# A change to a kernel

A Trainium2 kernel in raw Bass. Each change is traced through the code before it is run; then its result is given, and at the end why.

## The inputs

The reference program's inputs, by name, type and shape:

~~~text
x: float32 [16, 56, 128]
ctx_1024: float32 [16, 1500, 128]
mask_BxS2_bk0: bool [16, 1500]
mask_BxS_bk0: bool [16, 56]
g_xattn: float32 [2]
g_ffn: float32 [2]
L0_xattn_Wq: float32 [128, 1024]
L0_xattn_Wkv: float32 [128, 2048]
L0_xattn_Wout: float32 [1024, 128]
L0_xattn_bout: float32 [128]
L0_ffn_input_ids: int32 [2, 64]
L0_ffn_gate_w: float32 [16, 128]
L0_ffn_gate_b: float32 [16]
L0_ffn_w13: float32 [16, 128, 128]
L0_ffn_w2: float32 [16, 128, 64]
L0_ffn_w13_s: float32 [128, 128]
L0_ffn_w2_s: float32 [128, 64]
L1_xattn_Wq: float32 [128, 128]
L1_xattn_Wk: float32 [128, 128]
L1_xattn_Wv: float32 [128, 128]
L1_xattn_gru_wih: float32 [384, 128]
L1_xattn_gru_whh: float32 [384, 128]
L1_xattn_gru_bih: float32 [384]
L1_xattn_gru_bhh: float32 [384]
L1_xattn_slot_norm_w: float32 [128]
L1_xattn_input_norm_w: float32 [128]
L1_ffn_gate_w: float32 [128, 32]
L1_ffn_gate_b: float32 [32]
L1_ffn_w1: float32 [32, 128, 512]
L1_ffn_b1: float32 [32, 512]
L1_ffn_w2: float32 [32, 512, 128]
L1_ffn_b2: float32 [32, 128]
~~~

## The kernel

This version passes the check below. Parts that the changes do not touch are left out, as marked.

~~~python
from contextlib import ExitStack
import concourse.bass as bass
from concourse import mybir
F32 = mybir.dt.float32
BF16 = mybir.dt.bfloat16
I32 = mybir.dt.int32
U32 = mybir.dt.uint32
U8 = mybir.dt.uint8
ALU = mybir.AluOpType
ACT = mybir.ActivationFunctionType
AX = mybir.AxisListType
B, S, D, M = 16, 56, 128, 1500
T = B * S
HALF = T // 2
NT = T // 128
H, DH = 16, 64
QT = 128 // H
TILES = S // QT
BT = B * TILES
KB, KN = 4, M // 4
KP, KC = 125, 3
ITEMS = BT * KB
BIG = 1e30
NOTHING = BT
UNUSED = BT + 1
KEY_BUFS = 4
E0, F0, TOP0, ROUTE = 16, 64, 4, 2.5
PAIRS = E0 // 2
PARTS = 96
CP, CC = 125, 12
GB = 8
GROUPS = B // GB
QB = GB // 2
QS = QB * S
ITERS = 3
HB = 2 * QB
CH = CC // 2
PHASES = 2 * ITERS
KW = 129
WIDE = 96
E1, F1, TOP1, CAP = 32, 512, 2, 68
FC = F1 // 128
SLOTS = E1 * CAP
ST = SLOTS // 128
YC = (ST + 3) // 4
TRASH = SLOTS
EARLY = 8
def build_program(nc, t):
    with ExitStack() as ctx:
        def sb(name, shape, dt=F32):
            return ctx.enter_context(nc.sbuf_tensor(name, shape, dt))
        def sem(name):
            return ctx.enter_context(nc.semaphore(name))
# ... lines 54 to 56 left out
        ident = sb("ident", [128, 128])
        before = sb("before", [128, 128])
# ... lines 59 to 71 left out
        G = folded[:, 0:H * 128].rearrange("p (h j) -> p h j", h=H)
        MO = folded[:, H * 128:].rearrange("p (h j) -> p h j", h=H)
        MS = sb("MS", [128, 128])
# ... lines 75 to 95 left out
        item_n = sb("item_n", [1, 1], I32)
        m_run = sb("m_run", [128, 1])
        l_run = sb("l_run", [128, 1])
        l_inv = sb("l_inv", [128, 1])
        m_before = sb("m_before", [128, 2])
        m_block = sb("m_block", [128, 2])
        m_minus = sb("m_minus", [128, 2])
        rescale = sb("rescale", [128, 2])
        l_block = sb("l_block", [128, 2])
        gate_bout = sb("gate_bout", [128, 1])
        gw0 = sb("gw0", [128, E0])
        gb0 = sb("gb0", [128, E0])
# ... lines 108 to 149 left out
        early_w = sb("early_w", [128, EARLY, 2 * F1])
        region = sb("region", [128, 24 * 2 * F1])
        work = sb("work", [128, 4 * CC * S + 7 * HALF])
        used = {"region": 0, "work": 0, "early": 0}
        early = early_w[:, :, :].rearrange("p e c -> p (e c)")
        def carve(n, where="region"):
            tile = {"region": region, "work": work, "early": early}[where]
            used[where] += n
            assert used[where] <= tile.shape[1]
            return tile[:, used[where] - n:used[where]]
        tilesT = carve(H * (T + 2 * QT)).rearrange("p (h s) -> p h s", h=H)
        wqT, wkT, wvT, wo = (carve(H // 2 * 128).rearrange("p (h i) -> p h i", i=128) for _ in range(4))
        msq2 = carve(2 * CC * 128)
        msq = [msq2[:, k * CC * 128:(k + 1) * CC * 128] for k in range(2)]
        zero = msq2[:, 0:SLOTS]
        padd6 = carve(CC // 2 * 128)
        padd = [carve(CC // 4 * 128, "work") for _ in range(2)]
        item_bt = carve(ITEMS + 2).bitcast(I32)
        item_blk = carve(ITEMS + 2).bitcast(I32)
        item_dst = carve(ITEMS + 2).bitcast(I32)
        mctx = [carve(CC * 128, "early") for _ in range(KEY_BUFS)]
        hot_r = [carve(ITEMS // 2, "early").bitcast(BF16) for _ in range(KB)]
        iota_r = carve(ITEMS, "early")
        km8 = carve(376, "early").bitcast(U8)
        key_sel = carve(B * B, "early")[:CP, :].rearrange("p (b j) -> p b j", b=B)
        keep_d = carve(BT * QT, "work")
        not_first = carve(ITEMS + 1, "work")
        first_neg = carve(ITEMS + 1, "work")
        mask_row = [carve(96, "work").bitcast(U8) for _ in range(2)]
        mask_b = [carve(188, "work").bitcast(BF16) for _ in range(2)]
        Qk = [carve(128, "work") for _ in range(2)]
        P = carve(KN, "work")
        PT = carve(KC * 128, "work").rearrange("p (c r) -> p c r", c=KC)
        acc = carve(128, "work")
        On = carve(128, "work")
        ictx = [carve(KC * 128, w).rearrange("p (c d) -> p c d", c=KC) for w in ("region", "work")]
        ictxT = [carve(KN, "work") for _ in range(2)]
        used["early"] = 0
        w13 = carve(2 * E0 * F0, "early").rearrange("p (g n) -> p g n", g=2)
        w2p = carve(PAIRS * 128, "early").rearrange("p (e d) -> p e d", e=PAIRS)
        pair_sel = carve(PAIRS * 64, "early").bitcast(BF16).rearrange("p (e d) -> p e d", e=PAIRS)
# ... lines 191 to 198 left out
        A = [carve(CC * S, "work").rearrange("p (c s) -> p c s", c=CC) for _ in range(2)]
# ... lines 200 to 217 left out
        ps = ctx.enter_context(nc.psum_tensor("ps", [128, 8, 512], F32))
        ld_x = sem("ld_x")
# ... lines 220 to 223 left out
        ld_itemT = [sem(f"ld_itemT{k}") for k in range(2)]
        ld_item = [sem(f"ld_item{k}") for k in range(2)]
# ... lines 226 to 235 left out
        const = sem("const")
# ... lines 237 to 261 left out
        qa_ev = sem("qa_ev")
# ... lines 263 to 267 left out
        items_ok = sem("items_ok")
        q_tile = sem("q_tile")
        s_mm = sem("s_mm")
# ... lines 271 to 274 left out
        p_exp = sem("p_exp")
        pt_mm = sem("pt_mm")
        pt_ev = sem("pt_ev")
        o_mm = sem("o_mm")
# ... lines 279 to 358 left out
        def half(h):
            return slice(h * HALF, (h + 1) * HALF)
        def bcast(ap, n):
            return ap.unsqueeze(len(ap.shape)).to_broadcast([*ap.shape, n])
        def over_tiles(ap):
            return ap.unsqueeze(1).to_broadcast([ap.shape[0], NT, ap.shape[1]])
        def phases(eng, phase):
            for g in range(GROUPS):
                phase(g, 0, g * PHASES)
                with eng.Fori(0, ITERS - 1) as it:
                    for w in (1, 2):
                        phase(g, w, eng.snap(it * 2 + (g * PHASES + w)))
                phase(g, PHASES - 1, g * PHASES + PHASES - 1)
        def quad(g, k):
            return slice((g * 2 + k) * QS, (g * 2 + k + 1) * QS)
        def slot_rows_after(c):
            return (min((c + 1) * 512, SLOTS) - 1) // (4 * CAP) * 4 + 3
        def loads_next(g, w):
            return w == 0 or (w == PHASES - 1 and g + 1 < GROUPS)
        def prepares(g, w):
            return w < PHASES - 1 or g + 1 < GROUPS
        @block.sync
        def _(sp):
            sp.dma_start(xT[:, :], t["xT"]).then_inc(ld_x, 16)
            ctx_b = t["ctx"].rearrange("b (p c) d -> b p (c d)", p=CP)
            def load_batch(dst, b, done):
                for p0, p1 in ((0, 112), (112, CP)):
                    sp.dma_start(dst[p0:p1, :], ctx_b[bass.ds(b, 1), p0:p1, :].rearrange("a p c -> (a p) c")).then_inc(done, 16)
            load_batch(mctx[0], 0, ld_mctx[0])
            for dst, name in ((wqT, "wqT"), (wkT, "wkT")):
# ... lines 389 to 407 left out
            with sp.Fori(1, B // KEY_BUFS) as i:
                for k in range(KEY_BUFS):
                    sp.wait_ge(key_sq, i * KEY_BUFS + (k - KEY_BUFS + 1))
                    sp.wait_ge(key_add, i * KEY_BUFS + (k - KEY_BUFS + 1))
                    load_batch(mctx[k], i * KEY_BUFS + k, ld_mctx[k])
            sp.wait_ge(items_ok, 1)
            n = sp.value_load(item_n[0:1, 0:1], min_val=1, max_val=ITEMS)
            def load_item(j, k, values=True):
                blk = sp.value_load(item_blk[0:1, bass.ds(j, 1)], min_val=0, max_val=B * KB - 1)
                sp.wait_ge(s_mm, j + 1)
                sp.dma_start(ictxT[k], t["ctxT_blk"][bass.ds(blk, 1), :, :].rearrange("a p c -> (a p) c")).then_inc(ld_itemT[k], 16)
                sp.dma_start(mask_row[k][0:1, 0:KN], t["kv_blk"][bass.ds(blk, 1), :]).then_inc(ld_itemT[k], 16)
                if not values:
                    return
                sp.wait_ge(o_mm, j + 1)
                sp.dma_start(ictx[k][:KP, :, :], t["ctx_blk"][bass.ds(blk, 1), :, :].rearrange("a (p c) d -> (a p) c d", c=KC)).then_inc(ld_item[k], 16)
            with sp.Fori(0, (n + 1) // 2) as i:
                for k in range(2):
                    load_item(sp.snap(i * 2 + k), k)
            load_item(sp.snap((n + 1) // 2 * 2), 0, values=False)
            sp.wait_ge(y_mm, 2)
            for g in range(GROUPS):
                for s in range(GB):
# ... lines 431 to 450 left out
        def _(gp):
# ... lines 452 to 456 left out
            gp.memset(key_sel[:, :, :], 0.0).then_inc(const, 1)
            gp.memset(ident[:, :], 0.0).then_inc(const, 1)
            gp.wait_ge(const, 7)
            gp.affine_select(out=ident[:, :], in_=ident[:, :], compare_op=ALU.not_equal, fill=1.0, base=0,
# ... lines 461 to 473 left out
            gp.iota(trash[:, :, :], pattern=[[NT * 128, TOP1], [128, NT]], base=TRASH, channel_multiplier=1,
                    allow_small_or_imprecise_dtypes=True).then_inc(const, 1)
            gp.memset(item_bt[0:1, :], NOTHING).then_inc(const, 1)
            gp.memset(item_blk[0:1, :], 0).then_inc(const, 1)
            gp.memset(item_dst[0:1, :], UNUSED).then_inc(const, 1)
            gp.memset(not_first, 0.0).then_inc(const, 1)
            gp.memset(first_neg, 0.0).then_inc(const, 1)
            gp.memset(acc, 0.0).then_inc(const, 1)
            gp.memset(On, 0.0).then_inc(const, 1)
            gp.memset(m_run[:, :], 0.0).then_inc(const, 1)
            gp.memset(l_run[:, :], 1.0).then_inc(const, 1)
            gp.memset(zero, 0.0).then_inc(const, 1)
            gp.memset(tilesT[:, :, T:T + 2 * QT], 0.0).then_inc(const, 1)
            gp.wait_ge(const, CONSTS - 1)
            gp.tensor_copy(before_b[:, :], before[:, :]).then_inc(const, 1)
            gp.wait_ge(const, CONSTS)
            gp.dma_start(xe_dram[0:SLOTS, :].rearrange("(p n) d -> p (n d)", p=128), zero).then_inc(st_zero, 16)
            with gp.Fori(0, B // KEY_BUFS) as i:
# ... lines 492 to 500 left out
            gp.wait_ge(plan_list, 1)
            gp.dma_start(w13, t["w13"]).then_inc(ld_ffn0, 16)
            gp.dma_start(w2p, t["w2p"]).then_inc(ld_ffn0, 16)
            gp.tensor_copy(ident_b, ident[:, :]).then_inc(pair_ok, 1)
            gp.memset(parts, 0.0).then_inc(pair_ok, 1)
            gp.memset(pair_sel, 0.0).then_inc(pair_ok, 1)
            gp.wait_ge(pair_ok, 3)
            for r in range(0, PARTS, 32):
                rows = pair_sel[r:r + E0].rearrange("p e (a i) -> p e a i", a=2)
                gp.affine_select(out=rows, in_=rows, compare_op=ALU.not_equal, fill=1.0, base=0,
                                 pattern=[[-2, PAIRS], [-1, 2], [0, F0]], channel_multiplier=1).then_inc(pair_ok, 1)
            gp.wait_ge(pair_ok, 6)
            gp.wait_ge(items_ok, 1)
            gp.wait_ge(qa_ev, 2 * H)
            n = gp.value_load(item_n[0:1, 0:1], min_val=1, max_val=ITEMS)
            def item_queries(j, k, loads):
                bt = gp.value_load(item_bt[0:1, bass.ds(j, 1)], min_val=0, max_val=BT)
                gp.wait_ge(ld_itemT[k], loads)
                gp.wait_ge(s_mm, j + 1)
                gp.tensor_copy(Qk[k].rearrange("p (h q) -> p h q", h=H), tilesT[:, :, bass.ds(bt * QT, QT)])
                gp.tensor_scalar(mask_b[k][0:1, 0:KN], mask_row[k][0:1, 0:KN], -1.0, BIG, ALU.add, ALU.mult).then_inc(q_tile, 1)
            item_queries(0, 0, 32)
            with gp.Fori(0, (n + 1) // 2) as i:
                item_queries(gp.snap(i * 2 + 1), 1, i * 32 + 32)
                item_queries(gp.snap(i * 2 + 2), 0, i * 32 + 64)
            gp.wait_ge(y_mm, 2)
            gp.memset(qT_all, 0.0).then_inc(q_pad, 1)
            gp.wait_ge(rk_sd, 1)
            def key_rms(g):
                for s in range(GB):
                    if g:
                        gp.wait_ge(u_mm, (g * PHASES - 2) * QB + s + 1)
                    gp.tensor_copy(keys[:, s, :, 128:KW], rms[:, g * GB + s, :].unsqueeze(2)).then_inc(key_col, 1)
            def slot_squares(u, k):
                gp.wait_ge(sl_ok, u + 1)
                gp.tensor_tensor(sq1, slots_x[:, k, :], slots_x[:, k, :], ALU.mult).then_inc(q_sq, 1)
# ... lines 537 to 540 left out
            def phase(g, w, u):
                if prepares(g, w):
                    slot_squares(u + 1, 1 - w % 2)
                if w == PHASES - 1 and g + 1 < GROUPS:
                    key_rms(g + 1)
# ... lines 546 to 557 left out
            for k in range(TOP1):
                for j in range(NT):
                    gp.indirect_dma_start(yg[:, k, j * 128:(j + 1) * 128], None, ys_dram,
                                          bass.IndirectOffsetOnAxis(ap=gidx[:, k, j:j + 1].bitcast(U32), axis=0)).then_inc(ld_yg, 16)
        @block.scalar
        def _(act):
            def ln(k):
                for h in range(2):
                    act.wait_ge(ln_cent, 2 * k + h + 1)
                    act.activation(sq[:, half(h)], cen[:, half(h)], ACT.Square).then_inc(ln_sq, 1)
                for h in range(2):
                    act.wait_ge(ln_var, 2 * k + h + 1)
                    act.activation(rstd[:, half(h)], ps[:, 2 + h, 0:HALF], ACT.Sqrt, bias=eps_ln[:, :]).then_inc(ln_sd, 1)
            act.wait_ge(const, CONSTS)
            ln(0)
            act.wait_ge(st_zero, 16)
            def squares(i, k, b):
                act.wait_ge(ld_mctx[k], i * 32 + 32)
                act.wait_ge(key_ss, b + 1)
                act.activation(msq[k % 2][:CP, :], mctx[k][:CP, :], ACT.Square).then_inc(key_sq, 1)
# ... lines 578 to 584 left out
            def head_queries(b):
                for h in range(2):
                    act.wait_ge(qa_mm, b * 2 + (h + 1))
                    act.copy(tilesT[:, bass.ds(b, 1), half(h)], ps[:, h, 0:HALF].unsqueeze(1)).then_inc(qa_ev, 1)
            with act.Fori(0, B // KEY_BUFS - 1) as i:
                for k in range(KEY_BUFS):
# ... lines 591 to 597 left out
            act.activation(gates[:, :], gates_in[:, :], ACT.Tanh).then_inc(gates_ok, 1)
            def probabilities(j, k):
                act.wait_ge(m_neg, j + 1)
                act.activation(rescale[:, k:k + 1], m_before[:, k:k + 1], ACT.Exp, bias=m_minus[:, k:k + 1])
                act.activation(P, ps[:, k, 0:KN], ACT.Exp, bias=m_minus[:, k:k + 1],
                               accum_out=l_block[:, k:k + 1]).then_inc(p_exp, 1)
            def keep_result(j):
                dst = act.value_load(item_dst[0:1, bass.ds(j, 1)], min_val=0, max_val=UNUSED)
                act.wait_ge(ot_mm, j + 1)
                act.copy(tilesT[:, :, bass.ds(dst * QT, QT)], ps[:, 4, 0:128].rearrange("p (h q) -> p h q", h=H)).then_inc(ot_ev, 1)
            act.wait_ge(items_ok, 1)
            n = act.value_load(item_n[0:1, 0:1], min_val=1, max_val=ITEMS)
            probabilities(0, 0)
            with act.Fori(0, (n + 1) // 2) as i:
                for k in range(2):
                    j = act.snap(i * 2 + k)
                    act.wait_ge(pt_mm, j + 1)
                    act.wait_ge(o_mm, j + 2)
                    act.copy(PT[:KP].rearrange("p c r -> p (c r)"), ps[:KP, 2, 0:KC * 128]).then_inc(pt_ev, 1)
                    probabilities(j + 1, 1 - k)
                    keep_result(j)
            keep_result(act.snap((n + 1) // 2 * 2))
            act.wait_ge(key_ss, B + 2)
            act.activation(rms[:, :, :], sumsq[:, :, :], ACT.Sqrt, bias=eps_rms[:CP, :], scale=1.0 / D).then_inc(rk_sd, 1)
            ln(1)
            act.wait_ge(lg0_mm, 1)
# ... lines 624 to 634 left out
            def exponentials(g, k, u, m):
                (s, h), a, b = divmod(m, 2), m // 2 % 2, g * GB + k * QB + m // 2
                act.wait_ge(a_neg, u * HB + (m + 1))
                if not isinstance(u, int) or u * QB + s >= 2:
                    act.wait_ge(u_mm, u * QB + (s - 1))
                for c in range(CH):
                    q = h * CH + c
                    i = act.activation(A[a][:CP, q, :], ps[:CP, 2 + 2 * a + h, c * S:(c + 1) * S], ACT.Exp,
                                       bias=nb[:, a, q:q + 1], scale=rkey[:, b, q:q + 1], accum_out=sm[:, a, q:q + 1])
                i.then_inc(a_exp, 1)
            def gates_of(v):
                act.wait_ge(gate_mm, v + 1)
                act.activation(rt, ps[:, 0, 0:QS], ACT.Tanh, bias=hb[:, 0:1], scale=0.5).then_inc(gru_t, 1)
                act.activation(zt, ps[:, 0, QS:2 * QS], ACT.Tanh, bias=hb[:, 1:2], scale=0.5).then_inc(gru_t, 1)
                act.wait_ge(gru_v, v * 2 + 2)
                act.activation(nt, tmp, ACT.Tanh, bias=bih[:, 2:3]).then_inc(gru_n, 1)
            def slot_rms(u):
                act.wait_ge(q_var, u + 1)
                act.activation(rstd1, ps[:, 0, 0:QS], ACT.Sqrt, bias=eps_rms[:, :]).then_inc(q_sd, 1)
            slot_rms(0)
            exponentials(0, 0, 0, 0)
            exponentials(0, 0, 0, 1)
            def phase(g, w, u):
                k = w % 2
                for m in range(HB):
                    if m + 2 < HB:
                        exponentials(g, k, u, m + 2)
                    elif prepares(g, w):
                        exponentials(g + w // (PHASES - 1), 1 - k, u + 1, m + 2 - HB)
                    if m == 0 and (g, w) != (0, 0):
                        gates_of(u - 1)
                    if m == 2 and prepares(g, w):
                        slot_rms(u + 1)
# ... lines 668 to 670 left out
            act.wait_ge(rt1, 3)
            act.activation(pr, lg, ACT.Exp).then_inc(rt1_exp, 1)
            for c in range(4):
                act.wait_ge(tok_mm, c + 1)
# ... lines 675 to 681 left out
            def slot_rows(c):
                j0, j1 = 4 * c, min(4 * c + 4, ST)
                act.wait_ge(yt_mm, c + 1)
                act.copy(ysr[:, j0:j1, :].rearrange("p n d -> p (n d)"), ps[:, 6 + c % 2, 0:(j1 - j0) * 128]).then_inc(yt_ev, 1)
# ... lines 686 to 697 left out
        def _(v):
            def ln(k):
                for h in range(2):
                    v.wait_ge(ln_mean, 2 * k + h + 1)
                    v.tensor_tensor(cen[:, half(h)], xT[:, half(h)], ps[:, h, 0:HALF], ALU.subtract).then_inc(ln_cent, 1)
                for h in range(2):
                    v.wait_ge(ln_sd, 2 * k + h + 1)
                    v.reciprocal(rstd[:, half(h)], rstd[:, half(h)]).then_inc(ln_rec, 1)
                for h in range(2):
                    v.wait_ge(ln_rec, 2 * k + h + 1)
                    v.tensor_tensor(xln[:, half(h)], cen[:, half(h)], rstd[:, half(h)], ALU.mult).then_inc(ln_out, 1)
            def chain(signal):
                count = [0]
                def step(ins, wait=True):
                    count[0] += 1
                    ins.then_inc(signal, 1)
                    if wait:
                        v.wait_ge(signal, count[0])
                step.count = count
                return step
            v.wait_ge(const, CONSTS)
            v.wait_ge(ld_x, 16)
            ln(0)
            v.sem_inc(key_ss, 2)
            v.sem_inc(key_sum, 2)
            v.sem_inc(key_add3, 1)
            v.sem_inc(s_mm, 2)
            v.sem_inc(o_mm, 2)
            v.sem_inc(on_ok, 1)
            v.sem_inc(ot_ev, 1)
            def key_squares(b, k):
                v.wait_ge(key_sq, b + 1)
                v.tensor_reduce(sumsq[:, bass.ds(b, 1), :], msq[k][:CP, :].rearrange("p (a c d) -> p a c d", a=1, d=D),
                                AX.X, ALU.add).then_inc(key_ss, 1)
            for b in range(2):
# ... lines 733 to 755 left out
            for b in range(KB):
                step(v.tensor_scalar(lists_w[:, b, 1:2], btidx[:, :], float(KB), float(b), ALU.mult, ALU.add), wait=False)
                step(v.tensor_copy(first_w[:, b, :], firstc[:, b:b + 1].to_broadcast([BT, 128])), wait=False)
            step(v.scalar_tensor_tensor(btidx[:, :], btidx[:, :], float(TILES), bidx[:, :], ALU.mult, ALU.add))
            for b in range(KB):
                step(v.tensor_scalar(lists_w[:, b, 0:1], btidx[:, :], -float(NOTHING), None, ALU.add), wait=False)
                step(v.tensor_scalar(lists_w[:, b, 2:3], btidx[:, :], -float(UNUSED), lastc[:, b:b + 1], ALU.add, ALU.mult))
            assert step.count[0] == PLAN_LISTS
# ... lines 764 to 770 left out
            v.tensor_tensor(keep_d[:BT, :].rearrange("p (b t q) -> p t b q", t=TILES, q=QT),
                            bcast(ident[:BT, 0:BT].rearrange("p (t b) -> p t b", t=TILES), QT),
                            keepq[:, :].unsqueeze(1).unsqueeze(1).to_broadcast([BT, TILES, B, QT]), ALU.mult).then_inc(plan_hot, 1)
            key_squares(6, 0)
            v.wait_ge(fold_ev, 8)
# ... lines 776 to 783 left out
            step(v.tensor_scalar(first_neg[:, 0:ITEMS], ps[:, 6, 0:ITEMS], -BIG, None, ALU.mult))
            v.tensor_scalar(item_n[:, :], ps[0:1, 2, 1:2], 1.0, None, ALU.max).then_inc(items_ok, 1)
            key_squares(9, 1)
            with v.Fori(5, B // 2) as i:
# ... lines 788 to 790 left out
            v.tensor_reduce(mean_rows[:, :], ps[:B, 3, 0:CC // 4 * 128].rearrange("p (c d) -> p d c", d=D), AX.X, ALU.add).then_inc(mean_ev, 1)
            def block_maximum(j, k):
                v.wait_ge(s_mm, j + 3)
                v.scalar_tensor_tensor(m_before[:, k:k + 1], m_run[:, :], not_first[:, bass.ds(j, 1)],
                                       first_neg[:, bass.ds(j, 1)], ALU.mult, ALU.add).then_inc(m_prev, 1)
                v.tensor_reduce(m_block[:, k:k + 1], ps[:, k, 0:KN], AX.X, ALU.max).then_inc(s_max, 1)
                v.wait_ge(m_prev, j + 1)
                v.wait_ge(s_max, j + 1)
                v.tensor_tensor(m_run[:, :], m_block[:, k:k + 1], m_before[:, k:k + 1], ALU.max).then_inc(m_new, 1)
                v.wait_ge(m_new, j + 1)
                v.tensor_scalar(m_minus[:, k:k + 1], m_run[:, :], -1.0, None, ALU.mult).then_inc(m_neg, 1)
            def accumulate(j, k):
                v.wait_ge(p_exp, j + 1)
                v.scalar_tensor_tensor(l_run[:, :], l_run[:, :], rescale[:, k:k + 1], l_block[:, k:k + 1],
                                       ALU.mult, ALU.add).then_inc(l_ok, 1)
                v.wait_ge(l_ok, j + 1)
                v.reciprocal(l_inv[:, :], l_run[:, :]).then_inc(rl_ok, 1)
                v.wait_ge(o_mm, j + 3)
                v.scalar_tensor_tensor(acc, acc, rescale[:, k:k + 1], ps[:, 3, 0:128],
                                       ALU.mult, ALU.add).then_inc(acc_ok, 1)
                v.wait_ge(acc_ok, j + 1)
                v.wait_ge(rl_ok, j + 1)
                v.tensor_scalar(On, acc, l_inv[:, :], None, ALU.mult).then_inc(on_ok, 1)
            v.wait_ge(ld_small, 16 * SMALL)
            v.tensor_scalar(hb[:, :], bih[:, :], 0.5, None, ALU.mult).then_inc(hb_ok, 1)
            v.wait_ge(hb_ok, 1)
            v.scalar_tensor_tensor(hb[:, :], bhh[:, :], 0.5, hb[:, :], ALU.mult, ALU.add).then_inc(hb_ok, 1)
            v.tensor_scalar(wkey_s[:, :], wkey[:, :], float(D) ** -0.5, None, ALU.mult).then_inc(hb_ok, 1)
            n = v.value_load(item_n[0:1, 0:1], min_val=1, max_val=ITEMS)
            block_maximum(0, 0)
            with v.Fori(0, (n + 1) // 2) as i:
                for k in range(2):
                    j = v.snap(i * 2 + k)
                    block_maximum(j + 1, 1 - k)
                    accumulate(j, k)
            keep, base, part = cen, sq, rstd
            v.wait_ge(mean_mm, 1)
            v.tensor_copy(meanT[:, :], ps[:, 7, 0:B]).then_inc(mean_ev, 1)
            v.wait_ge(gates_ok, 1)
            step = chain(y_keep)
            step(v.tensor_tensor(gate_bout[:, :], bout[:, :], gates[:, 0:1], ALU.mult), wait=False)
            v.wait_ge(keep_mm, 1)
            for h in range(2):
# ... lines 834 to 893 left out
            def maxima(g, k, u, m):
                (s, h), a, b, n = divmod(m, 2), m // 2 % 2, g * GB + k * QB + m // 2, u * HB + m
                c = slice(h * CH, (h + 1) * CH)
                v.wait_ge(a_mm, n + 1)
                v.tensor_reduce(mx[:, a, c], ps[:CP, 2 + 2 * a + h, 0:CH * S].rearrange("p (c s) -> p c s", s=S),
                                AX.X, ALU.max).then_inc(a_max, 1)
                v.wait_ge(a_max, n + 1)
                v.scalar_tensor_tensor(nb[:, a, c], mx[:, a, c], -1.0, rkey[:, b, c], ALU.mult, ALU.mult).then_inc(a_neg, 1)
            def attention(g, k, u, m):
                (s, h), a, b, n = divmod(m, 2), m // 2 % 2, g * GB + k * QB + m // 2, u * HB + m
                c = slice(h * CH, (h + 1) * CH)
                v.wait_ge(a_exp, n + 1)
                v.reciprocal(rs[:, a, c], sm[:, a, c]).then_inc(a_rec, 1)
                v.wait_ge(a_rec, n + 1)
                v.tensor_tensor(rs[:, a, c], rs[:, a, c], rkey[:, b, c], ALU.mult).then_inc(a_w, 1)
                v.wait_ge(a_w, n + 1)
                v.tensor_tensor(A[a][:CP, c, :], A[a][:CP, c, :], bcast(rs[:, a, c], S), ALU.mult).then_inc(a_att, 1)
            def update(u, s):
                n, a = u * QB + s, s % 2
                v.wait_ge(u_mm, n + 1)
                v.tensor_scalar(zr[:, a, :], ps[:S, 6 + a, 128:KW], 1e-6, None, ALU.add).then_inc(z_add, 1)
                v.wait_ge(z_add, n + 1)
                v.reciprocal(zr[:, a, :], zr[:, a, :]).then_inc(z_rec, 1)
                v.wait_ge(z_rec, n + 1)
                v.tensor_scalar(UnN[:S, s, :], ps[:S, 6 + a, 0:128], zr[:, a, :], None, ALU.mult).then_inc(un_ok, 1)
            def gru_inputs(v_):
                v.wait_ge(ut_mm, v_ + 1)
                v.tensor_scalar(Un, ps[:, 1, 0:QS], wkey[:, 0:1], None, ALU.mult).then_inc(u_ok, 1)
                v.tensor_scalar(hn, ps[:, 1, QS:2 * QS], bhh[:, 2:3], None, ALU.add).then_inc(hn_ok, 1)
            def gru_candidate(v_):
                v.wait_ge(hn_ok, v_ + 1)
                v.wait_ge(gru_t, v_ * 2 + 2)
                v.scalar_tensor_tensor(tmp, rt, 1.0, hn, ALU.add, ALU.mult).then_inc(gru_v, 1)
                v.wait_ge(gru_v, v_ * 2 + 1)
                v.scalar_tensor_tensor(tmp, tmp, 0.5, ps[:, 1, 0:QS], ALU.mult, ALU.add).then_inc(gru_v, 1)
            def gru_slots_new(v_, k, dst):
                v.wait_ge(gru_n, v_ + 1)
                v.tensor_tensor(rt, slots_x[:, k, :], nt, ALU.subtract).then_inc(gru_new, 1)
                v.wait_ge(gru_new, v_ * 2 + 1)
                v.scalar_tensor_tensor(rt, zt, 1.0, rt, ALU.add, ALU.mult).then_inc(gru_new, 1)
                v.wait_ge(gru_new, v_ * 2 + 2)
                return v.scalar_tensor_tensor(dst, rt, 0.5, nt, ALU.mult, ALU.add)
            def finish(v_, g, k):
                gru_slots_new(v_, k, tmp).then_inc(gru_last, 1)
                v.wait_ge(gru_last, g * 2 + k + 1)
                v.scalar_tensor_tensor(xT[:, quad(g, k)], tmp, gates[:, 1:2], xT[:, quad(g, k)], ALU.mult, ALU.add).then_inc(x_new, 1)
            def slot_norm(u, k):
                v.wait_ge(q_sd, u + 1)
                v.reciprocal(rstd1, rstd1).then_inc(q_rec, 1)
                v.wait_ge(q_rec, u + 1)
                v.scalar_tensor_tensor(sn, slots_x[:, k, :], wslot[:, 0:1], rstd1, ALU.mult, ALU.mult).then_inc(q_sn, 1)
            def queries(u, k):
                v.wait_ge(q_mm, u + 1)
                v.tensor_scalar(qT[:, k, 0:QS], ps[:, 1, 0:QS], wkey_s[:, :], None, ALU.mult).then_inc(q_ok, 1)
# ... lines 948 to 1054 left out
        def _(pe):
            def ln(k):
                for h in range(2):
                    if k:
                        pe.wait_ge(x_new, 4 + 2 * GROUPS if k == 3 else 2 * k - 1 + h)
                    pe.matmul(ps[:, h, 0:HALF], mean_w[:, :], xT[:, half(h)], start=True, stop=True).then_inc(ln_mean, 1)
                for h in range(2):
                    pe.wait_ge(ln_sq, 2 * k + h + 1)
                    pe.matmul(ps[:, 2 + h, 0:HALF], mean_w[:, :], sq[:, half(h)], start=True, stop=True).then_inc(ln_var, 1)
            pe.wait_ge(const, CONSTS)
            pe.wait_ge(ld_x, 16)
            ln(0)
            pe.wait_ge(ld_attn, 64)
# ... lines 1068 to 1079 left out
            for b in range(B):
# ... lines 1081 to 1083 left out
                for h in range(2):
                    if b:
                        pe.wait_ge(qa_ev, 2 * b - 1 + h)
                    pe.matmul(ps[:, h, 0:HALF], G[:, b, :], xln[:, half(h)], start=True, stop=True).then_inc(qa_mm, 1)
                if b == 3:
# ... lines 1089 to 1091 left out
                if b == 6:
                    pe.wait_ge(plan_hot, KB)
                    pe.wait_ge(plan, PLAN_LISTS)
                    for bank, col, left in ((4, 0, lambda b: lists_w[:, b, 0:1]), (5, 0, lambda b: lists_w[:, b, 1:2]),
# ... lines 1096 to 1100 left out
                    mm.then_inc(plan_list, 1)
            pe.wait_ge(items_ok, 1)
            def item_scores(j, k, loads):
                pe.wait_ge(ld_itemT[k], loads)
                pe.wait_ge(q_tile, j + 1)
                pe.matmul(ps[:, k, 0:KN], Qk[k], ictxT[k], start=True, stop=False)
                pe.matmul(ps[:, k, 0:KN], ones_b[0:1, :], mask_b[k][0:1, 0:KN], start=False, stop=True).then_inc(s_mm, 1)
            def transpose_result(j):
                pe.wait_ge(on_ok, j + 1)
                pe.wait_ge(ot_ev, j + 1)
                pe.matmul(ps[:, 4, 0:128], On, ident[:, :], start=True, stop=True).then_inc(ot_mm, 1)
            n = pe.value_load(item_n[0:1, 0:1], min_val=1, max_val=ITEMS)
            item_scores(0, 0, 32)
            with pe.Fori(0, (n + 1) // 2) as i:
                for k in range(2):
                    j = pe.snap(i * 2 + k)
                    pe.wait_ge(p_exp, j + 1)
                    for c in range(KC):
                        mm = pe.transpose(ps[:KP, 2, c * 128:(c + 1) * 128],
                                          P.rearrange("p (m c) -> p c m", c=KC)[:, c, :], ident[:, :])
                    mm.then_inc(pt_mm, 1)
                    item_scores(j + 1, 1 - k, i * 32 + (32, 64)[k])
                    transpose_result(j)
                    pe.wait_ge(pt_ev, j + 1)
                    pe.wait_ge(ld_item[k], i * 16 + 16)
                    for c in range(KC):
                        mm = pe.matmul(ps[:, 3, 0:128], PT[:KP, c, :], ictx[k][:KP, c, :], start=(c == 0), stop=(c == KC - 1))
                    mm.then_inc(o_mm, 1)
            last = pe.snap((n + 1) // 2 * 2)
            transpose_result(last)
            pe.wait_ge(mean_ev, 1)
            pe.matmul(ps[:, 7, 0:B], mean_rows[:, :], ident[:B, 0:B], start=True, stop=True).then_inc(mean_mm, 1)
            pe.wait_ge(plan_hot, KB + 1)
            pe.wait_ge(p_exp, last + 1)
            for h in range(2):
                mm = pe.matmul(ps[:, h, 0:HALF], ones[:BT, :], keep_d[:BT, half(h)], start=True, stop=True)
            mm.then_inc(keep_mm, 1)
            pe.wait_ge(fold_sum, 1)
            pe.wait_ge(mean_ev, 2)
            pe.matmul(ps[:, 7, 0:B], MS[:, :], meanT[:, :], start=True, stop=True).then_inc(ymean_mm, 1)
            pe.wait_ge(ot_ev, last + 2)
            for h in range(2):
                for head in range(H):
# ... lines 1144 to 1152 left out
            def hidden(j):
                pair, h = divmod(j, 2)
                p = 128 if pair < PAIRS else F0
                if j >= 2:
                    pe.wait_ge(e0_up, j - 1)
                for g in range(2):
                    w = w13[:, g, pair * 2 * F0:(pair + 1) * 2 * F0] if pair < PAIRS else ws[:, g * F0:(g + 1) * F0]
                    mm = pe.matmul(ps[:p, 2 * (j % 2) + g, 0:HALF], w, xln[:, half(h)], start=True, stop=True)
                mm.then_inc(e0_mm, 1)
            def shares(j):
                pair, h = divmod(j, 2)
                if pair < PAIRS:
                    if j >= 2:
                        pe.wait_ge(e0_h, j - 1)
                    pe.matmul(ps[:, 6 + j % 2, 0:HALF], pair_sel[:PARTS, pair, :], combT[:PARTS, half(h)],
                              start=True, stop=True).then_inc(e0_share, 1)
# ... lines 1169 to 1181 left out
            def down(j):
                pair, h = divmod(j, 2)
                if pair < PAIRS:
                    pe.wait_ge(e0_h, j + 1)
                else:
                    pe.wait_ge(e0_up, j + 1)
                w, x = (w2p[:, pair, :], hh[j % 2]) if pair < PAIRS else (w2s[:, :], hh[j % 2][:F0, :])
                pe.matmul(ps[:, 4 + h, 0:HALF], w, x, start=(pair == 0), stop=(pair == PAIRS),
                          skip_group_check=True).then_inc(e0_y, 1)
# ... lines 1191 to 1202 left out
            def scores(g, k, u, m):
                (s, h), a, n = divmod(m, 2), m // 2 % 2, u * HB + m
                pe.wait_ge(q_ok, u + 1)
                pe.wait_ge(ld_keys[k * QB + s], (g + 1) * 48)
                if not isinstance(n, int) or n >= 4:
                    pe.wait_ge(a_exp, n - 3)
                for c in range(CH):
                    mm = pe.matmul(ps[:CP, 2 + 2 * a + h, c * S:c * S + WIDE],
                                   keysT[:, k * QB + s, :].rearrange("p (m c) -> p c m", c=CC)[:, h * CH + c, :],
                                   qT[:, k, s * S:s * S + WIDE], start=True, stop=True)
                mm.then_inc(a_mm, 1)
            def update(g, k, u, m):
                (s, h), a, n = divmod(m, 2), m // 2 % 2, u * QB + m // 2
                pe.wait_ge(a_att, u * HB + (m + 1))
                if h == 0:
                    pe.wait_ge(key_col, g * GB + k * QB + s + 1)
                    if not isinstance(n, int) or n >= 2:
                        pe.wait_ge(un_ok, n - 1)
                for c in range(h * CH, (h + 1) * CH):
                    mm = pe.matmul(ps[:S, 6 + a, 0:KW], A[a][:CP, c, :], keys[:, k * QB + s, c, :],
                                   start=(c == 0), stop=(c == CC - 1), skip_group_check=True)
                if h == 1:
                    mm.then_inc(u_mm, 1)
            def gru_start(v_, k):
                if not isinstance(v_, int) or v_ > 0:
                    pe.wait_ge(gru_v, v_ * 2)
                for gate in range(2):
                    pe.matmul(ps[:, 0, gate * QS:(gate + 1) * QS], whh[:, gate * D:(gate + 1) * D],
                              slots_x[:, k, :], start=(gate == 0), stop=False, skip_group_check=True)
                pe.wait_ge(un_ok, (v_ + 1) * QB)
                pe.matmul(ps[:, 1, QS:2 * QS], whh[:, 2 * D:3 * D], slots_x[:, k, :], start=True, stop=True)
                for s in range(QB):
                    mm = pe.transpose(ps[:, 1, s * S:(s + 1) * S], UnN[:S, s, :], ident[:S, 0:S])
                mm.then_inc(ut_mm, 1)
            def gru_gates(v_):
                pe.wait_ge(u_ok, v_ + 1)
                for gate in range(2):
                    pe.matmul(ps[:, 0, gate * QS:(gate + 1) * QS], F1w[:, gate * D:(gate + 1) * D], Un,
                              start=False, stop=True, skip_group_check=True)
                pe.wait_ge(hn_ok, v_ + 1)
                pe.matmul(ps[:, 1, 0:QS], F1w[:, 2 * D:3 * D], Un, start=True, stop=True).then_inc(gate_mm, 1)
            def slot_var(u):
                pe.wait_ge(q_sq, u + 1)
                pe.matmul(ps[:, 0, 0:QS], mean_w[:, :], sq1, start=True, stop=True).then_inc(q_var, 1)
            def queries(u):
                pe.wait_ge(q_sn, u + 1)
                pe.matmul(ps[:, 1, 0:QS], G1[:, :], sn, start=True, stop=True).then_inc(q_mm, 1)
# ... lines 1250 to 1298 left out
            def weights(e):
                return early_w[:, e, :] if e < EARLY else late_w[:, e - EARLY, :]
# ... lines 1301 to 1313 left out
            def result(e):
                g = e // 4
                if e % 4 == 0 and g >= 2:
                    pe.wait_ge(ye_ok, g - 1)
                pe.wait_ge(h_ok, e + 1)
                for c in range(FC):
                    mm = pe.matmul(ps[:, 2 + g % 2, e % 4 * CAP:e % 4 * CAP + WIDE], weights(e)[:, F1 + c * 128:F1 + (c + 1) * 128],
                                   hT[e % 2][:, c * CAP:c * CAP + WIDE], start=(c == 0), stop=(c == FC - 1))
                mm.then_inc(ye_mm, 1)
            def slot_rows(c):
                pe.wait_ge(ye_ok, slot_rows_after(c) // 4 + 1)
                if c >= 2:
                    pe.wait_ge(yt_ev, c - 1)
                for j in range(4 * c, min(4 * c + 4, ST)):
                    mm = pe.transpose(ps[:, 6 + c % 2, j % 4 * 128:(j % 4 + 1) * 128], ysT[:, j * 128:(j + 1) * 128], ident[:, :])
                mm.then_inc(yt_mm, 1)
# ... lines 1330 to 1342 left out
SMALL = 20
CONSTS = 27
PLAN_LISTS = 34
def kernel(**inputs):
# ... lines 1347 to 1351 left out
    def heads(w):
        return w.T.reshape(H // 2, 2 * DH, D).transpose(1, 0, 2)
# ... lines 1354 to 1396 left out
    tensors = {k: nc.dram_tensor(f"in_{k}", v.shape, U8 if v.dtype == bool else _mybir.dt.from_np(v.dtype),
                                 kind="ExternalInput").ap()
               for k, v in arrays.items()}
    tensors["xe_scratch"] = nc.dram_tensor("xe_scratch", (SLOTS + TOP1 * T, D), _mybir.dt.float32).ap()
    tensors["ys_scratch"] = nc.dram_tensor("ys_scratch", (SLOTS, D), _mybir.dt.float32).ap()
    tensors["out"] = nc.dram_tensor("out_x", (T, D), _mybir.dt.float32, kind="ExternalOutput").ap()
# ... lines 1403 to 1406 left out
~~~

## The check

Each version is built for the chip and then run in the instruction-level simulator with its race detector on. The run must end, and the outputs must be finite and agree with the reference within bounds. A version can fail by a data race, a semaphore race, a deadlock, NaN or inf, wrong values, a read of memory that it has not written, or a refusal by the build. The simulator fills memory that was never written with NaN and refuses most reads of bytes that still belong to an earlier tile. The race detector takes semaphore waits and drains, with what follows from them, as order. Queue order serves between TensorE's matmuls and transposes, except in the row-tile case below; on another engine it does not order a compute instruction's write after an earlier compute instruction's read, whatever the distance. It also counts as data races, when nothing orders them, two engines on one PSUM bank and 32-partition quadrant, reads included; two matmuls from different row tiles of one tiling mode into one bank and quadrant; and two Pool instructions in which different Q7 cores both read or both write the same 16 partitions, the cores being counted from each operand's start partition. A wait on an engine's compute instruction covers its earlier compute instructions. Most reads of SBUF or PSUM bytes last written under another tensor's name are refused, padding included.

## Change 1, to the kernel above

~~~diff
--- before.py
+++ after.py
@@ -24,6 +24,7 @@
 NOTHING = BT
 UNUSED = BT + 1
 KEY_BUFS = 4
+AHEAD = 2
 E0, F0, TOP0, ROUTE = 16, 64, 4, 2.5
 PAIRS = E0 // 2
 PARTS = 96
@@ -100,8 +101,6 @@
         m_before = sb("m_before", [128, 2])
         m_block = sb("m_block", [128, 2])
         m_minus = sb("m_minus", [128, 2])
-        rescale = sb("rescale", [128, 2])
-        l_block = sb("l_block", [128, 2])
         gate_bout = sb("gate_bout", [128, 1])
         gw0 = sb("gw0", [128, E0])
         gb0 = sb("gb0", [128, E0])
@@ -150,10 +149,11 @@
         early_w = sb("early_w", [128, EARLY, 2 * F1])
         region = sb("region", [128, 24 * 2 * F1])
         work = sb("work", [128, 4 * CC * S + 7 * HALF])
-        used = {"region": 0, "work": 0, "early": 0}
+        used = {"region": 0, "work": 0, "early": 0, "early_rest": 0}
         early = early_w[:, :, :].rearrange("p e c -> p (e c)")
+        early_rest = early[:, 6224:]
         def carve(n, where="region"):
-            tile = {"region": region, "work": work, "early": early}[where]
+            tile = {"region": region, "work": work, "early": early, "early_rest": early_rest}[where]
             used[where] += n
             assert used[where] <= tile.shape[1]
             return tile[:, used[where] - n:used[where]]
@@ -164,21 +164,23 @@
         zero = msq2[:, 0:SLOTS]
         padd6 = carve(CC // 2 * 128)
         padd = [carve(CC // 4 * 128, "work") for _ in range(2)]
-        item_bt = carve(ITEMS + 2).bitcast(I32)
-        item_blk = carve(ITEMS + 2).bitcast(I32)
-        item_dst = carve(ITEMS + 2).bitcast(I32)
+        item_bt = carve(ITEMS + AHEAD).bitcast(I32)
+        item_blk = carve(ITEMS + AHEAD).bitcast(I32)
+        item_dst = carve(ITEMS + AHEAD).bitcast(I32)
         mctx = [carve(CC * 128, "early") for _ in range(KEY_BUFS)]
         hot_r = [carve(ITEMS // 2, "early").bitcast(BF16) for _ in range(KB)]
         iota_r = carve(ITEMS, "early")
         km8 = carve(376, "early").bitcast(U8)
         key_sel = carve(B * B, "early")[:CP, :].rearrange("p (b j) -> p b j", b=B)
         keep_d = carve(BT * QT, "work")
-        not_first = carve(ITEMS + 1, "work")
-        first_neg = carve(ITEMS + 1, "work")
+        not_first = carve(ITEMS + AHEAD, "early_rest")
+        first_neg = carve(ITEMS + AHEAD, "early_rest")
+        rescale = carve(ITEMS + AHEAD, "early_rest")
+        l_block = carve(ITEMS + AHEAD, "early_rest")
         mask_row = [carve(96, "work").bitcast(U8) for _ in range(2)]
         mask_b = [carve(188, "work").bitcast(BF16) for _ in range(2)]
         Qk = [carve(128, "work") for _ in range(2)]
-        P = carve(KN, "work")
+        P = [carve(KN, "work") for _ in range(2)]
         PT = carve(KC * 128, "work").rearrange("p (c r) -> p c r", c=KC)
         acc = carve(128, "work")
         On = carve(128, "work")
@@ -412,19 +414,17 @@
                     load_batch(mctx[k], i * KEY_BUFS + k, ld_mctx[k])
             sp.wait_ge(items_ok, 1)
             n = sp.value_load(item_n[0:1, 0:1], min_val=1, max_val=ITEMS)
-            def load_item(j, k, values=True):
+            def load_item(j, k):
                 blk = sp.value_load(item_blk[0:1, bass.ds(j, 1)], min_val=0, max_val=B * KB - 1)
                 sp.wait_ge(s_mm, j + 1)
                 sp.dma_start(ictxT[k], t["ctxT_blk"][bass.ds(blk, 1), :, :].rearrange("a p c -> (a p) c")).then_inc(ld_itemT[k], 16)
                 sp.dma_start(mask_row[k][0:1, 0:KN], t["kv_blk"][bass.ds(blk, 1), :]).then_inc(ld_itemT[k], 16)
-                if not values:
-                    return
-                sp.wait_ge(o_mm, j + 1)
-                sp.dma_start(ictx[k][:KP, :, :], t["ctx_blk"][bass.ds(blk, 1), :, :].rearrange("a (p c) d -> (a p) c d", c=KC)).then_inc(ld_item[k], 16)
             with sp.Fori(0, (n + 1) // 2) as i:
                 for k in range(2):
                     load_item(sp.snap(i * 2 + k), k)
-            load_item(sp.snap((n + 1) // 2 * 2), 0, values=False)
+            for k in range(AHEAD):
+                load_item(sp.snap((n + 1) // 2 * 2 + k), k)
+            sp.wait_ge(ld_item[0], (n + 1) // 2 * 16 + 16)
             sp.wait_ge(y_mm, 2)
             for g in range(GROUPS):
                 for s in range(GB):
@@ -501,6 +501,20 @@
             gp.wait_ge(plan_list, 1)
             gp.dma_start(w13, t["w13"]).then_inc(ld_ffn0, 16)
             gp.dma_start(w2p, t["w2p"]).then_inc(ld_ffn0, 16)
+            gp.wait_ge(items_ok, 1)
+            gp.wait_ge(qa_ev, 2 * H)
+            n = gp.value_load(item_n[0:1, 0:1], min_val=1, max_val=ITEMS)
+            def item_queries(j, k, loads):
+                bt = gp.value_load(item_bt[0:1, bass.ds(j, 1)], min_val=0, max_val=BT)
+                gp.wait_ge(ld_itemT[k], loads)
+                gp.wait_ge(s_mm, j + 1)
+                gp.tensor_copy(Qk[k].rearrange("p (h q) -> p h q", h=H), tilesT[:, :, bass.ds(bt * QT, QT)])
+                gp.tensor_scalar(mask_b[k][0:1, 0:KN], mask_row[k][0:1, 0:KN], -1.0, BIG, ALU.add, ALU.mult).then_inc(q_tile, 1)
+            for k in range(AHEAD):
+                item_queries(k, k, 32)
+            with gp.Fori(0, (n + 1) // 2) as i:
+                for k in range(2):
+                    item_queries(gp.snap(i * 2 + (k + AHEAD)), k, i * 32 + 64)
             gp.tensor_copy(ident_b, ident[:, :]).then_inc(pair_ok, 1)
             gp.memset(parts, 0.0).then_inc(pair_ok, 1)
             gp.memset(pair_sel, 0.0).then_inc(pair_ok, 1)
@@ -510,19 +524,6 @@
                 gp.affine_select(out=rows, in_=rows, compare_op=ALU.not_equal, fill=1.0, base=0,
                                  pattern=[[-2, PAIRS], [-1, 2], [0, F0]], channel_multiplier=1).then_inc(pair_ok, 1)
             gp.wait_ge(pair_ok, 6)
-            gp.wait_ge(items_ok, 1)
-            gp.wait_ge(qa_ev, 2 * H)
-            n = gp.value_load(item_n[0:1, 0:1], min_val=1, max_val=ITEMS)
-            def item_queries(j, k, loads):
-                bt = gp.value_load(item_bt[0:1, bass.ds(j, 1)], min_val=0, max_val=BT)
-                gp.wait_ge(ld_itemT[k], loads)
-                gp.wait_ge(s_mm, j + 1)
-                gp.tensor_copy(Qk[k].rearrange("p (h q) -> p h q", h=H), tilesT[:, :, bass.ds(bt * QT, QT)])
-                gp.tensor_scalar(mask_b[k][0:1, 0:KN], mask_row[k][0:1, 0:KN], -1.0, BIG, ALU.add, ALU.mult).then_inc(q_tile, 1)
-            item_queries(0, 0, 32)
-            with gp.Fori(0, (n + 1) // 2) as i:
-                item_queries(gp.snap(i * 2 + 1), 1, i * 32 + 32)
-                item_queries(gp.snap(i * 2 + 2), 0, i * 32 + 64)
             gp.wait_ge(y_mm, 2)
             gp.memset(qT_all, 0.0).then_inc(q_pad, 1)
             gp.wait_ge(rk_sd, 1)
@@ -598,23 +599,29 @@
             act.activation(gates[:, :], gates_in[:, :], ACT.Tanh).then_inc(gates_ok, 1)
             def probabilities(j, k):
                 act.wait_ge(m_neg, j + 1)
-                act.activation(rescale[:, k:k + 1], m_before[:, k:k + 1], ACT.Exp, bias=m_minus[:, k:k + 1])
-                act.activation(P, ps[:, k, 0:KN], ACT.Exp, bias=m_minus[:, k:k + 1],
-                               accum_out=l_block[:, k:k + 1]).then_inc(p_exp, 1)
+                act.activation(rescale[:, bass.ds(j, 1)], m_before[:, k:k + 1], ACT.Exp, bias=m_minus[:, k:k + 1])
+                act.activation(P[k], ps[:, k, 0:KN], ACT.Exp, bias=m_minus[:, k:k + 1],
+                               accum_out=l_block[:, bass.ds(j, 1)]).then_inc(p_exp, 1)
             def keep_result(j):
                 dst = act.value_load(item_dst[0:1, bass.ds(j, 1)], min_val=0, max_val=UNUSED)
                 act.wait_ge(ot_mm, j + 1)
                 act.copy(tilesT[:, :, bass.ds(dst * QT, QT)], ps[:, 4, 0:128].rearrange("p (h q) -> p h q", h=H)).then_inc(ot_ev, 1)
+            def load_rows(j, k):
+                blk = act.value_load(item_blk[0:1, bass.ds(j, 1)], min_val=0, max_val=B * KB - 1)
+                act.dma_start(ictx[k][:KP, :, :], t["ctx_blk"][bass.ds(blk, 1), :, :].rearrange("a (p c) d -> (a p) c d", c=KC)).then_inc(ld_item[k], 16)
             act.wait_ge(items_ok, 1)
             n = act.value_load(item_n[0:1, 0:1], min_val=1, max_val=ITEMS)
-            probabilities(0, 0)
+            load_rows(0, 0)
+            for k in range(AHEAD):
+                probabilities(k, k)
             with act.Fori(0, (n + 1) // 2) as i:
                 for k in range(2):
                     j = act.snap(i * 2 + k)
                     act.wait_ge(pt_mm, j + 1)
                     act.wait_ge(o_mm, j + 2)
                     act.copy(PT[:KP].rearrange("p c r -> p (c r)"), ps[:KP, 2, 0:KC * 128]).then_inc(pt_ev, 1)
-                    probabilities(j + 1, 1 - k)
+                    load_rows(j + 1, 1 - k)
+                    probabilities(j + AHEAD, k)
                     keep_result(j)
             keep_result(act.snap((n + 1) // 2 * 2))
             act.wait_ge(key_ss, B + 2)
@@ -715,9 +722,6 @@
                         v.wait_ge(signal, count[0])
                 step.count = count
                 return step
-            v.wait_ge(const, CONSTS)
-            v.wait_ge(ld_x, 16)
-            ln(0)
             v.sem_inc(key_ss, 2)
             v.sem_inc(key_sum, 2)
             v.sem_inc(key_add3, 1)
@@ -725,6 +729,9 @@
             v.sem_inc(o_mm, 2)
             v.sem_inc(on_ok, 1)
             v.sem_inc(ot_ev, 1)
+            v.wait_ge(const, CONSTS)
+            v.wait_ge(ld_x, 16)
+            ln(0)
             def key_squares(b, k):
                 v.wait_ge(key_sq, b + 1)
                 v.tensor_reduce(sumsq[:, bass.ds(b, 1), :], msq[k][:CP, :].rearrange("p (a c d) -> p a c d", a=1, d=D),
@@ -799,14 +806,14 @@
                 v.tensor_tensor(m_run[:, :], m_block[:, k:k + 1], m_before[:, k:k + 1], ALU.max).then_inc(m_new, 1)
                 v.wait_ge(m_new, j + 1)
                 v.tensor_scalar(m_minus[:, k:k + 1], m_run[:, :], -1.0, None, ALU.mult).then_inc(m_neg, 1)
-            def accumulate(j, k):
+            def accumulate(j):
                 v.wait_ge(p_exp, j + 1)
-                v.scalar_tensor_tensor(l_run[:, :], l_run[:, :], rescale[:, k:k + 1], l_block[:, k:k + 1],
+                v.scalar_tensor_tensor(l_run[:, :], l_run[:, :], rescale[:, bass.ds(j, 1)], l_block[:, bass.ds(j, 1)],
                                        ALU.mult, ALU.add).then_inc(l_ok, 1)
                 v.wait_ge(l_ok, j + 1)
                 v.reciprocal(l_inv[:, :], l_run[:, :]).then_inc(rl_ok, 1)
                 v.wait_ge(o_mm, j + 3)
-                v.scalar_tensor_tensor(acc, acc, rescale[:, k:k + 1], ps[:, 3, 0:128],
+                v.scalar_tensor_tensor(acc, acc, rescale[:, bass.ds(j, 1)], ps[:, 3, 0:128],
                                        ALU.mult, ALU.add).then_inc(acc_ok, 1)
                 v.wait_ge(acc_ok, j + 1)
                 v.wait_ge(rl_ok, j + 1)
@@ -817,12 +824,13 @@
             v.scalar_tensor_tensor(hb[:, :], bhh[:, :], 0.5, hb[:, :], ALU.mult, ALU.add).then_inc(hb_ok, 1)
             v.tensor_scalar(wkey_s[:, :], wkey[:, :], float(D) ** -0.5, None, ALU.mult).then_inc(hb_ok, 1)
             n = v.value_load(item_n[0:1, 0:1], min_val=1, max_val=ITEMS)
-            block_maximum(0, 0)
+            for k in range(AHEAD):
+                block_maximum(k, k)
             with v.Fori(0, (n + 1) // 2) as i:
                 for k in range(2):
                     j = v.snap(i * 2 + k)
-                    block_maximum(j + 1, 1 - k)
-                    accumulate(j, k)
+                    block_maximum(j + AHEAD, k)
+                    accumulate(j)
             keep, base, part = cen, sq, rstd
             v.wait_ge(mean_mm, 1)
             v.tensor_copy(meanT[:, :], ps[:, 7, 0:B]).then_inc(mean_ev, 1)
@@ -1110,16 +1118,17 @@
                 pe.wait_ge(ot_ev, j + 1)
                 pe.matmul(ps[:, 4, 0:128], On, ident[:, :], start=True, stop=True).then_inc(ot_mm, 1)
             n = pe.value_load(item_n[0:1, 0:1], min_val=1, max_val=ITEMS)
-            item_scores(0, 0, 32)
+            for k in range(AHEAD):
+                item_scores(k, k, 32)
             with pe.Fori(0, (n + 1) // 2) as i:
                 for k in range(2):
                     j = pe.snap(i * 2 + k)
                     pe.wait_ge(p_exp, j + 1)
                     for c in range(KC):
                         mm = pe.transpose(ps[:KP, 2, c * 128:(c + 1) * 128],
-                                          P.rearrange("p (m c) -> p c m", c=KC)[:, c, :], ident[:, :])
+                                          P[k].rearrange("p (m c) -> p c m", c=KC)[:, c, :], ident[:, :])
                     mm.then_inc(pt_mm, 1)
-                    item_scores(j + 1, 1 - k, i * 32 + (32, 64)[k])
+                    item_scores(j + AHEAD, k, i * 32 + 64)
                     transpose_result(j)
                     pe.wait_ge(pt_ev, j + 1)
                     pe.wait_ge(ld_item[k], i * 16 + 16)
@@ -1131,7 +1140,7 @@
             pe.wait_ge(mean_ev, 1)
             pe.matmul(ps[:, 7, 0:B], mean_rows[:, :], ident[:B, 0:B], start=True, stop=True).then_inc(mean_mm, 1)
             pe.wait_ge(plan_hot, KB + 1)
-            pe.wait_ge(p_exp, last + 1)
+            pe.wait_ge(p_exp, last + AHEAD)
             for h in range(2):
                 mm = pe.matmul(ps[:, h, 0:HALF], ones[:BT, :], keep_d[:BT, half(h)], start=True, stop=True)
             mm.then_inc(keep_mm, 1)
~~~

### Trace

1. The hunks, in order.
   - `AHEAD = 2` is added.
   - The SBUF tensors `rescale` and `l_block` ([128, 2]) go away.
   - A view `early_rest = early[:, 6224:]` becomes a carve target.
   - Item lists use `ITEMS + AHEAD`.
   - `not_first`, `first_neg`, `rescale` and `l_block` (450 columns each) move into `early_rest`, and `P` becomes two tiles in `work`.
   - SP's `load_item` loses the value load, gains one tail item, and waits on `ld_item[0]`.
   - Pool's item queries move ahead of the pair setup and run two items ahead.
   - ACT issues `load_rows`, writes per-item rescale/l_block columns, and alternates `P[k]`.
   - DVE's initial `sem_inc`s move before `ln(0)`; `block_maximum` runs two ahead; `accumulate` indexes by j.
   - PE scores two ahead, and the keep matmul waits `p_exp >= last + AHEAD`.

2. Sizes. BT = 16*7 = 112, ITEMS = 448, KN = 375. The item lists stay at 450 columns, so region offsets do not move. The printed `work` carves through `ictxT` are 768 + 896 + 192 + 376 + 256 + 750 + 384 + 256 + 384 + 750 = 5012 of 5824. `early_rest` has 8192 - 6224 = 1968 columns, and 4*450 = 1800 fit.

3. Score pipeline. Does PE overwrite a bank that is still being read? `item_scores(j + AHEAD, k)` writes bank k, and PE has passed `p_exp, j + 1`. ACT had then read bank k for item j, and ACT's wait on `m_neg` covers DVE's reduction. Items 0 and 1 use banks 0 and 1. Their earlier reader is the qa evacuation, ordered by Pool's `gp.wait_ge(qa_ev, 2 * H)` before `q_tile`. This closes.

4. Loads. `s_mm` starts at 2. `load_item(j)` waits for j+1, so item j-2 is scored before its slot is refilled. For n = 448 the loop loads 0..447 and the tail loads 448 and 449. Pool takes items 0 and 1 at 32. In the loop, item 2i+2+k waits `i * 32 + 64`: i=0 gives 64, i=112 gives 3648, i=223 gives 7200. Slot k receives 225 loads, or 7200. Item 4's load waits for item 2's score, so two loads cannot mix their counts. Pool has waited for the whole previous count. This closes.

5. Value rows. `load_rows(j + 1, 1 - k)` follows ACT's wait `o_mm, j + 2`. With the initial 2, that means items through j-1 are finished, and item j-1 is the last reader of slot 1-k. Item 0 needs 16 on `ld_item[0]`, item 2 needs 32, and item 446 needs 3584. Slot 0 gets 225 loads, or 3600, and SP's wait is 224*16 + 16 = 3600. An ACT-issued DMA with dynamic DRAM indexing has a plain copy's form. This closes.

6. P and statistics. `P[k]` is rewritten by probabilities(j+2) only after `pt_mm, j + 1`. `m_before[k]` and `m_minus[k]` are rewritten after `s_mm >= j+5`, meaning item j+2 was scored, which PE does after `p_exp, j + 1`. `m_run` runs two items ahead of `accumulate`, but accumulation reads `rescale[j]` and `l_block[j]`, which keep their own columns. The m_run chain has `m_prev`, `m_new` and later waits covering earlier reads. This closes.

7. Deadlock. At j=0 PE needs p_exp 1, from scores 0. It then scores item 2, after load 2 (s_mm >= 3, true with item 0 scored) and q_tile 3. DVE's block_maximum(2) waits `s_mm` 5, which item 2's score gives, then accumulate(0) needs o_mm 3. PE reaches that after pt_ev 1, and ACT gives pt_ev before probabilities(2). A middle trip j=100 repeats this with 105 and 103. At the last trip j=447, item 449 is scored and p_exp reaches 450 = last + 2. `transpose_result(448)` needs on_ok 449, that is 448 plus the initial 1. No cycle appears.

8. Accumulator. Bank 3 is rewritten for item j+1 after `transpose_result(j+1)` waits on_ok j+2, so DVE finished reading it. `On` is rewritten after o_mm j+3, which follows PE's read of `On`. This closes. The earlier `sem_inc`s only bring the initial credits forward: Pool's first q_tile needs s_mm 1, which only DVE can supply, so PE's increments still come later.

9. The aliases in `early`. First-phase offsets are: mctx 0..6144, hot_r 6144..7040, iota_r 7040..7488, km8 7488..7864, key_sel 7864..8120. New offsets are: not_first 6224..6674, first_neg 6674..7124, rescale 7124..7574, l_block 7574..8024. So does a writer of the new names run while the old contents are still needed? ACT's rescale and l_block are written after item scores, and PE's loop over B (key sums, key_sel) precedes `item_scores` in PE order. For km8 and iota_r the plan's consumption leads to `items_ok`. Those two close as far as printed; the hidden readers of km8 cannot be quoted.

10. `first_neg` and `not_first` also have an early writer: `gp.memset(first_neg, 0.0).then_inc(const, 1)`, still full width. It covers 6674..7124, including iota_r columns 0..83 (7040..7124). Who fills iota_r, and when? The writer is in left-out lines. The constant count helps. Printed from `trash` on are 1 + 3 + 8 + 1 = 13 increments of CONSTS = 27, leaving 14 earlier: 7 counted by `gp.wait_ge(const, 7)`, and 7 from the affine_select/iota section. An iota constant is Pool work (the Trainium skill's GPSIMD reference gives `iota` to GPSIMD). All printed increments after `trash` are taken by other tiles, so a const-phase iota_r is filled before the memset. A DMA-filled iota_r, or one built after the constants, is the remaining alternative.

11. Following that: iota_r becomes 0,0,...,0 for columns 0..83, then 84, 85, and so on. The one-hot rows `hot_r` compare a slot number with iota_r. The item in slot 0 then matches 84 columns, and slots 1..83 match none. The list matmuls give item 0's bt, block and dst in columns 0..83; items 1..83 are never processed. Indices stay within the value_load limits and values stay finite, but those tiles keep wrong contents in `tilesT`. `item_n` counts as before, so no hang follows.

12. Could it show as a race instead? Both writes are Pool writes starting at partition 0, so the same Q7 cores handle the same partitions. DVE reads after `const, CONSTS`. No cross-engine pair is unordered. Ordering of the later `not_first` and `first_neg` writes against hot_r reads goes through `plan_list`. The tail columns 448 and 449, clobbered by hot_r and iota values (for example 82, 83), feed only spare items and are finite.

13. Weighing. The pipeline counts close everywhere printed. The one fault is the moved `first_neg` whose old startup memset now clears the head of `iota_r`. It is deterministic if iota_r is a Pool constant, as the counts suggest, though its writer is left out. The forecast is finite wrong values; a race report on the same overlap is the lesser alternative.

Verdict before the run: it gives wrong values (chance of passing: 27 in 100).

### Result

The version failed with a data race.

~~~text
RaceCondition: Single-core race (core 0)
WRITE(early_w) without proper synchronization with prior op WRITE(early_w) which is Pool instruction #18, but this WRITE is only synchronized with Pool instructions through #11.
Prior Instruction I-399 :  PL Iota out=[dt.float32@early_w_set+7040:[[8192, 128], [1, 448]]] pattern=[[1, 448]] base=0 channel_multiplier=0  update:S[const]++1
Current Instruction I-406 :  PL Memset out=[dt.float32@early_w_set+6674:[[8192, 128], [1, 450]]] mode=Const constant=0  update:S[const]++1
~~~

## Trying a fix

Step 10 found the overlap. Pool #18, I-399, is the iota over columns 7040..7487; I-406 is the `first_neg` memset over 6674..7123, ordered only through #11. A wait alone would leave the head of `iota_r` zeroed, so `first_neg` needs separate columns.

~~~diff
--- before.py
+++ after.py
@@ -175,5 +175,5 @@
         keep_d = carve(BT * QT, "work")
         not_first = carve(ITEMS + AHEAD, "early_rest")
-        first_neg = carve(ITEMS + AHEAD, "early_rest")
+        first_neg = carve(ITEMS + AHEAD, "work")
         rescale = carve(ITEMS + AHEAD, "early_rest")
         l_block = carve(ITEMS + AHEAD, "early_rest")
~~~

`first_neg` takes `work` columns 1664..2113, which held `not_first` in the passing kernel; the printed `work` total becomes 5462, below the old 5539. `not_first` stays at 6224..6673, clear of `iota_r`. `rescale` and `l_block` move to 6674..7573 and are written only after `items_ok`. What remains is a left-out alias in `work`, a left-out reader of `km8`, or another fault behind this early race. Passing is more likely than not. Chance of passing: 72 in 100.

The patched version passed the check.

The pass confirms that separate columns cure the fault; the patched version was not run on a chip. Two figures of the try are off: the old printed `work` total is 5535, not 5539, and `not_first` held `work` columns 1664..2112, while column 2113 was the first of the old `first_neg`. No order is added. Only the placement of `first_neg` in `early_rest` is given up. The passing run bears out that no left-out alias in `work` fails the check. `not_first` still shares `hot_r`'s columns from its startup memset on. That passed, though the writers of `hot_r` are left out.

## Why change 1 failed

The deciding rule comes from the message: two Pool writes to the same bytes need a wait or a drain between them, and Pool's queue order does not serve. Before the change `first_neg` lay in `work`, apart from `iota_r`, so none was needed.

A chip would likely be harmed too (not run). Both operands start at partition 0, and the Trainium skill's TensorE page calls GPSIMD per-Q7 strict FIFO. In that order the memset zeroes the first 84 columns of `iota_r` before the plan can use them.

The trace in hindsight. Step 12 went wrong. It said "Both writes are Pool writes starting at partition 0, so the same Q7 cores handle the same partitions" and then looked only for a cross-engine pair. That answers the rule about different Q7 cores, but not whether one Pool write is ordered after another. The check text grants queue order between TensorE instructions only. The last printed wait before the memset is `gp.wait_ge(const, 7)`, and the next one, `gp.wait_ge(const, CONSTS - 1)`, comes after it.

Steps 10 and 11 found the right overlap, 84 columns. The wrong lists of step 11 were not reached by the run, and the lines that build `hot_r` are left out. Step 12's "82, 83" for the tail of `first_neg` contradicts step 11: the memset comes after the iota, so in Pool's order columns 448 and 449 of `first_neg` hold 0. Step 13 then ranked wrong values first, though a race would be reported before any comparison of outputs. The message confirms the iota as Pool work, which step 10 had only inferred. The counts of steps 2, 4 and 5 hold.

To carry over. When a tile that Pool clears at startup is moved onto memory shared with another startup constant, compare the column ranges. If they overlap, look for a semaphore wait or a drain between the two Pool writes, and also ask whether the later write destroys a value still needed.
